# A change to a kernel

A Trainium2 kernel in Tile for eight cores. Each change is traced through the code before it is run; then its result is given, and at the end why.

## The inputs

From the reference program:

~~~python
kernel_name = 'mk_adj_resnorm_d4_adj_r2_c8e243'
~~~

The reference program's inputs, by name, type and shape, before any split over the cores:

~~~text
x: bfloat16 [4096, 64]
adj: bfloat16 [4096, 4096]
L0_gnn_W: bfloat16 [64, 64]
L0_gnn_b: bfloat16 [64]
L1_gnn_W: bfloat16 [64, 128]
L2_gnn_W: bfloat16 [64, 64]
L2_gnn_Theta: bfloat16 [64, 64]
L2_gnn_Wq: bfloat16 [64, 64]
L2_gnn_bq: bfloat16 [64]
L2_gnn_Wv: bfloat16 [64, 64]
L2_gnn_bv: bfloat16 [64]
L3_gnn_weight: bfloat16 [64, 64]
L3_gnn_bias: bfloat16 [64]
~~~

## The kernel

This version passes the check below. Parts that the changes do not touch are left out, as marked.

~~~python
import math
import concourse.bass as bass
from concourse import mybir
from concourse.masks import make_identity
F32 = mybir.dt.float32
BF = mybir.dt.bfloat16
Alu = mybir.AluOpType
Act = mybir.ActivationFunctionType
AX = mybir.AxisListType.X
GROUPS = [list(range(8))]
I16 = mybir.dt.int16
ENG = mybir.EngineType
STEP = 128.0
W_SCALE = 2.0**27
def input_shard_spec():
    return {}
def kernel(tc, ins, outs):
# ... lines 18 to 20 left out
    V, S, G, PE, SY = nc.vector, nc.scalar, nc.gpsimd, nc.tensor, nc.sync
# ... lines 22 to 25 left out
    with contextlib.ExitStack() as st:
        pool = st.enter_context(tc.sbuf_pool(name="sb", bufs=1))
        sm = st.enter_context(tc.sbuf_pool(name="sm", bufs=1))
        pbig = st.enter_context(tc.psum_pool(name="pbig", bufs=2))
        ptr = st.enter_context(tc.psum_pool(name="ptr", bufs=2))
        pmm = st.enter_context(tc.psum_pool(name="pmm", bufs=1))
        psm = st.enter_context(tc.psum_pool(name="psm", bufs=1))
        st.enter_context(tc.manual_schedule(engines={ENG.PE, ENG.DVE, ENG.Activation}))
        def gather(dst, src, pattern="R p f -> S p R f"):
            with tc.collective(replica_groups=GROUPS, shared_outs=[dst], sems=1) as cc:
                (recv,) = cc.sems
                kw = {"rearrange": pattern} if " S" in pattern.split("->")[0] else {"repeat": pattern}
                inc = cc.remote_dma_broadcast_einops(dst, src, remote_sem=recv, **kw)
                cc.wait_inc(recv, inc, acquire=[dst])
# ... lines 40 to 47 left out
        def load_A(t):
            for h in range(2):
                SY.dma_start(
# ... lines 51 to 55 left out
        SY.dma_start(out=xown[:], in_=x[bass.ds(row0, 512), :].rearrange("(t p) f -> p t f", p=128))
        def load(name, shape, src):
            w = pool.tile(shape, BF, name="w_" + name)
            SY.dma_start(out=w[:], in_=src)
            return w
        b0 = load("b0", [128, 64], ins["L0_gnn_b"][:].unsqueeze(0).to_broadcast([128, 64]))
# ... lines 62 to 67 stand in the diff
        def load_B(q):
            SY.dma_start(
                out=B[:, 4 * q : 4 * q + 4, :],
                in_=adj[q * 512 : (q + 1) * 512, bass.ds(row0, 512)].rearrange("(T p) c -> p T c", p=128),
            )
        for q in range(3):
            load_B(q)
# ... lines 75 to 84 stand in the diff
        identf = pool.tile([128, 128], F32, name="identf")
        make_identity(nc, identf[:])
        ones = pool.tile([128, 128], BF, name="ones")
# ... lines 88 to 98 stand in the diff
        V.scalar_tensor_tensor(out=tri[:], in0=ident[:], scalar=100 * STEP, in1=tri[:], op0=Alu.mult, op1=Alu.add)
        uwin = pool.tile([128, 64], BF, name="uwin")
        G.memset(uwin[:, 0:32], 1.0)
        G.memset(uwin[:, 32:64], 0.0)
        xaug = pool.tile([128, 32, 65], BF, name="xaug", tag="asb")
        G.memset(xaug[:, :, 64:65], 1.0)
        AT = pool.tile([128, 32, 512], BF, name="AT")
        HT = pool.tile([128, 32, 512], BF, name="HT")
        p0 = pmm.tile([128, 4, 65], F32, name="p0", tag="mm")
        def flip0(n):
            t, g = n // 4, n % 4
            wide = n % 2 == 0
            tp = (pbig if wide else ptr).tile([128, 8, 128], BF, name="tpw" if wide else "tp", tag="big" if wide else "tr")
            for k in range(8):
                T = g * 8 + k
                PE.transpose(tp[:, k, :], A[t][:, T * 128 : (T + 1) * 128], ident[:])
            dst = AT[:, g * 8 : g * 8 + 8, t * 128 : (t + 1) * 128]
            if n % 5 in (1, 3) and n < 15:
                S.activation(dst, tp[:], Act.Copy)
            else:
                V.tensor_copy(dst, tp[:])
        def agg0(n):
            t, g = n // 4, n % 4
            for T in range(8 * g, 8 * g + 8):
                PE.matmul(p0[:, t, :], lhsT=AT[:, T, t * 128 : (t + 1) * 128], rhs=xaug[:, T, :], start=(T == 0), stop=(T == 31))
        def xT_of(g):
            pt = ptr.tile([128, 8, 128], BF, name="pt", tag="tr")
            for k in range(8):
                T = 16 * g + 2 * k
# ... lines 128 to 131 left out
        def h0_of(g, xT0):
# ... lines 133 to 136 left out
            for a in range(2):
# ... lines 138 to 140 left out
                else:
                    S.activation(dst, ph[:, a * 8 : a * 8 + 8, :], Act.Copy)
        xTs = [xT_of(0), xT_of(1)]
        flip0(0)
        h0_of(0, xTs[0])
        flip0(1)
# ... lines 147 to 202 stand in the diff
                PE.transpose(p[:, t, :], xt[:, t, :], ident[:])
            xT = pool.tile([65, 512], BF, name="xT", tag="rowb")
# ... lines 205 to 231 stand in the diff
            V.tensor_scalar(AT[:, 4 * q : 4 * q + 4, :], AT[:, 4 * q : 4 * q + 4, :], 0.0, None, op0=Alu.not_equal)
        cnt = {}
        def w_count(t):
            if t == 0:
                cnt["p"] = psm.tile([128, 4, 32], F32, name="pcn", tag="sm")
            for T in range(32):
                PE.matmul(cnt["p"][:, t, :], lhsT=AT[:, T, t * 128 : (t + 1) * 128], rhs=uwin[:, 32 - T : 64 - T], start=(T == 0), stop=(T == 31))
            if t == 3:
                cnt["n"] = sm.tile([128, 4, 32], BF, name="cn", tag="xnd")
                S.activation(cnt["n"][:], cnt["p"][:], Act.Copy, scale=-STEP)
        def w_carry():
            pcr = ptr.tile([32, 4, 128], BF, name="pcr", tag="tr")
            for t in range(4):
                PE.transpose(pcr[:, t, :], cnt["n"][:, t, :], ident[:])
            S.activation(car[:].rearrange("a (t i) -> a t i", t=4), pcr[:], Act.Copy)
        w_done = [0]
        def w_fill(n, on_dve=False):
            for T in range(w_done[0], min(w_done[0] + n, 32)):
# ... lines 250 to 256 stand in the diff
            w_done[0] = min(w_done[0] + n, 32)
        Hp = [pool.tile([128, 4096], BF, name=f"Hp{t}") for t in range(4)]
        thv = []
# ... lines 260 to 294 stand in the diff
            V.tensor_scalar(ss[:], ss[:], 1e-16, None, op0=Alu.max)
            S.activation(ss[:], ss[:], Act.Ln)
            nrm = pool.tile([128, 4], F32, name="nrm", tag="nrm")
            S.activation(nrm[:], ss[:], Act.Exp, scale=0.5)
# ... lines 299 to 332 stand in the diff
            xnd = sm.tile([128, 4, 2, 64], BF, name="xnd", tag="xnd")
            for h in range(2):
# ... lines 335 to 341 stand in the diff
            xng = pool.tile([128, 8, 256], BF, name="xng", tag="xng")
            gather(xng[:], xns[:])
            pxf = psm.tile([64, 4, 128], F32, name="pxf", tag="sm")
            for t in range(4):
                PE.transpose(pxf[:, t, :], x[:, t, :], identf[:])
            xTf = sm.tile([64, 512], F32, name="xTf", tag="rowf")
            S.activation(xTf[:], pxf[:].rearrange("f t i -> f (t i)"), Act.Copy)
            q2 = psm.tile([128, 4, 128], F32, name="q2", tag="sm")
            for t in range(4):
# ... lines 351 to 357 stand in the diff
            V.tensor_scalar(asend[:, 32:36], asend[:, 32:36], 1e-16, None, op0=Alu.max)
# ... lines 359 to 365 stand in the diff
                f = sm.tile([128, 4], F32, name="f", tag="f", bufs=2)
                S.activation(f[:], mx[:], Act.Exp, bias=nm[:])
                return nm, f
            def row_sum(f, es):
                fs = sm.tile([128, 4], F32, name="fs", tag="fs", bufs=2)
                tot = sm.tile([128, 1], F32, name="tot", tag="tot", bufs=2)
                V.tensor_tensor_reduce(out=fs[:], in0=f[:], in1=es[:], op0=Alu.mult, op1=Alu.add, scale=1.0, scalar=0.0, accum_out=tot[:])
                return tot
            def chunks(lhs, rhs, place, out_exp, hooks, neg):
# ... lines 375 to 384 left out
                for n in range(16):
# ... lines 386 to 393 left out
                    V.tensor_tensor_reduce(out=hc, in0=pbv, in1=place(A[t][:], c), op0=Alu.mult, op1=Alu.max, scale=1.0, scalar=-3.0e38, accum_out=mx[:, c : c + 1])
                    neg(n, nx[:, c : c + 1], mx[:, c : c + 1])
                    hooks(n, t, c, mx, es, ess, True)
                    S.activation(out_exp(hc), hc, Act.Exp, bias=nx[:, c : c + 1], accum_out=es[:, c : c + 1])
# ... lines 398 to 402 left out
            if it == 0:
                for t in range(4):
                    later.append(lambda t=t: w_count(t))
# ... lines 406 to 412 stand in the diff
                tot = row_sum(rm[t][1], es)
                wb = sm.tile([128, 4], BF, name="wb", tag="wb", bufs=2)
                V.reciprocal(tot[:], tot[:])
                V.tensor_scalar(wb[:], rm[t][1][:], tot[:], None, op0=Alu.mult)
                column_sums(t, wb)
            def att_neg(n, o, i):
                (V if n >= 12 else G).tensor_scalar(o, i, -1.0, None, op0=Alu.mult)
            def att_hooks(n, t=0, c=0, mx=None, es=None, ess=None, early=False):
                if early or n < 0:
# ... lines 422 to 427 stand in the diff
                if c == 1 and t:
# ... lines 429 to 444 stand in the diff
            V.tensor_copy(asend[:, 0:32], pc[:])
            ag = pool.tile([128, 8, 36], F32, name="ag", tag="ag")
            gather(ag[:], asend[:])
            w_fill(1)
# ... lines 449 to 470 stand in the diff
                    for i in range(4):
                        r, a = 2 * q + i // 2, i % 2
                        for h in range(2):
                            T = 4 * r + 2 * h + a
                            PE.matmul(prs[q][64 * h : 64 * h + 64, i, :], lhsT=ident[0:32, T : T + 1].to_broadcast([32, 64]), rhs=cmT[:], start=True, stop=True)
                else:
                    V.tensor_tensor(out=xng[:, 2 * q : 2 * q + 2, :], in0=xng[:, 2 * q : 2 * q + 2, :], in1=prs[q][:].rearrange("p (r a) i -> p r (a i)", a=2), op=Alu.mult)
            prs = {}
            for q in (0, 1):
                mask_cols(q, 0)
                mask_cols(q, 1)
# ... lines 482 to 488 stand in the diff
                    T = g * 8 + k
                    PE.transpose(tp[:, k, :], Hp[t][:, T * 128 : (T + 1) * 128], ident[:])
                dst = HT[:, g * 8 : g * 8 + 8, t * 128 : (t + 1) * 128]
                if t >= 2 and g % 2:
                    V.tensor_copy(dst, tp[:])
                else:
                    S.activation(dst, tp[:], Act.Copy)
            def transposed(t):
                for g in range(4):
                    flip(t, g)
# ... lines 499 to 562 left out
            w_fill(3)
# ... lines 564 to 566 left out
            w_fill(2)
# ... lines 568 to 570 left out
            V.tensor_tensor(out=conn[:, 2:3], in0=conn[:, 2:3], in1=conn2[:], op=Alu.add)
            zs = sm.tile([128, 4], F32, name="zs", tag="zs")
            V.tensor_tensor(out=zs[:], in0=conn[:], in1=nrm[:], op=Alu.mult)
# ... lines 574 to 604 stand in the diff
                    for u in range(2):
                        T = 4 * r + 2 * k + u
                        for t in range(4):
                            PE.matmul(pa[:, r, u, :], lhsT=Hp[t][:, T * 128 : (T + 1) * 128], rhs=Tn[:, t, :], start=(t == 0), stop=(t == 3))
                S.activation(asb[:, k, 0:4, :, 0:64], pa[:, 0:4, :, :], Act.Copy)
                V.tensor_copy(asb[:, k, 4:8, :, 0:64], pa[:, 4:8, :, :])
                gather(ar[:, k, :, :], asb[:, k, :, :, :].rearrange("p r u f -> p r (u f)"), "R p S f -> S p R f")
            def edge_total(k):
                pr2 = psm.tile([128, 2, 65], F32, name="pr2", tag="sm")
                for r in range(8):
                    PE.matmul(pr2[:].rearrange("p u f -> p (u f)"), lhsT=ident[:], rhs=ar[:, k, r, :], start=(r == 0), stop=(r == 7))
# ... lines 616 to 668 stand in the diff
~~~

## The check

Each version is built for the chip and then run in the instruction-level simulator with its race detector on. The run must end, and the outputs must be finite and agree with the reference within bounds. A version can fail by a data race, a semaphore race, a deadlock, NaN or inf, wrong values, a read of memory that it has not written, or a refusal by the build. The simulator fills memory that was never written with NaN and refuses most reads of bytes that still belong to an earlier tile. Tile gives a tile its slot at its first write; tiles of one tag take their slots in the order in which the code first writes them, while other ready work may be reordered; a deadlock over slots is found when the kernel is built.

## Change 1, to the kernel above

~~~diff
--- before.py
+++ after.py
@@ -62,6 +62,8 @@
         W1 = load("W1", [64, 128], ins["L1_gnn_W"][:, :])
         W2 = load("W2", [64, 64], ins["L2_gnn_W"][:, :])
         Th = load("Th", [64, 64], ins["L2_gnn_Theta"][:, :])
+        bvb = load("bvb", [128, 64], ins["L2_gnn_bv"][:].unsqueeze(0).to_broadcast([128, 64]))
+        W3 = load("W3", [64, 64], ins["L3_gnn_weight"][:, :])
         load_A(2)
         load_A(3)
         B = pool.tile([128, 32, 512], BF, name="B")
@@ -75,10 +77,7 @@
         Wq = pool.tile([65, 64], BF, name="w_Wq")
         SY.dma_start(out=Wq[0:64, :], in_=ins["L2_gnn_Wq"][:, :])
         SY.dma_start(out=Wq[64:65, :], in_=ins["L2_gnn_bq"][:].unsqueeze(0))
-        Wv = pool.tile([65, 64], BF, name="w_Wv")
-        SY.dma_start(out=Wv[0:64, :], in_=ins["L2_gnn_Wv"][:, :])
-        SY.dma_start(out=Wv[64:65, :], in_=ins["L2_gnn_bv"][:].unsqueeze(0))
-        W3 = load("W3", [64, 64], ins["L3_gnn_weight"][:, :])
+        Wv = load("Wv", [64, 64], ins["L2_gnn_Wv"][:, :])
         b3 = load("b3", [128, 64], ins["L3_gnn_bias"][:].unsqueeze(0).to_broadcast([128, 64]))
         ident = pool.tile([128, 128], BF, name="ident")
         make_identity(nc, ident[:])
@@ -88,11 +87,13 @@
         G.memset(ones[:], 1.0)
         onesf = pool.tile([128, 128], F32, name="onesf")
         G.memset(onesf[:], 1.0)
-        zer2 = pool.tile([1, 256], BF, name="zer2")
-        G.memset(zer2[:], 0.0)
-        zer = zer2[:, 0:128]
+        zer = pool.tile([1, 128], BF, name="zer")
+        G.memset(zer[:], 0.0)
         epsc = pool.tile([128, 1], F32, name="epsc")
         G.memset(epsc[:], 1e-5)
+        WW = pool.tile([64, 128], F32, name="WW")
+        cen = pool.tile([64, 64], BF, name="cen")
+        V.tensor_scalar(cen[:], ident[0:64, 0:64], -1.0 / 64, None, op0=Alu.add)
         tri = pool.tile([128, 128], BF, name="tri")
         G.memset(tri[:], -STEP)
         G.affine_select(out=tri[:], in_=tri[:], pattern=[[-1, 128]], compare_op=Alu.is_gt, fill=0.0, base=0, channel_multiplier=1)
@@ -147,56 +148,75 @@
         h0_of(1, xTs[1])
         xb = pool.tile([128, 4, 64], F32, name="xb")
         V.tensor_tensor(out=xb[:], in0=xown[:], in1=b0[:].unsqueeze(1).to_broadcast([128, 4, 64]), op=Alu.add)
-        def layernorm(y, name, want_f32=True):
-            sq = sm.tile([128, 4, 64], F32, name="ln_q", tag="ln_q")
-            S.activation(sq[:], y[:], Act.Square)
-            s_ = sm.tile([128, 4], F32, name="ln_s", tag="ln_s")
-            V.tensor_reduce(out=s_[:], in_=y[:], axis=AX, op=Alu.add)
-            v = sm.tile([128, 4], F32, name="ln_v", tag="ln_v")
+        def ln_start(y, k):
+            h = slice(2 * k, 2 * k + 2)
+            sq = sm.tile([128, 2, 64], F32, name="ln_q", tag="ln_q", bufs=2)
+            S.activation(sq[:], y[:, h, :], Act.Square)
+            s_ = sm.tile([128, 2], F32, name="ln_s", tag="ln_s", bufs=2)
+            V.tensor_reduce(out=s_[:], in_=y[:, h, :], axis=AX, op=Alu.add)
+            v = sm.tile([128, 2], F32, name="ln_v", tag="ln_v", bufs=2)
             V.tensor_reduce(out=v[:], in_=sq[:], axis=AX, op=Alu.add)
-            m2 = sm.tile([128, 4], F32, name="ln_m2", tag="ln_m2")
+            m2 = sm.tile([128, 2], F32, name="ln_m2", tag="ln_m2", bufs=2)
             V.scalar_tensor_tensor(out=m2[:], in0=s_[:], scalar=1.0 / 64, in1=s_[:], op0=Alu.mult, op1=Alu.mult)
             V.tensor_tensor(out=v[:], in0=v[:], in1=m2[:], op=Alu.subtract)
+            return s_, v
+        def ln_rstd(v):
             S.activation(v[:], v[:], Act.Ln, bias=epsc[:], scale=1.0 / 64)
             S.activation(v[:], v[:], Act.Exp, scale=-0.5)
-            c = sm.tile([128, 4, 64], F32, name="ln_c", tag="ln_c")
-            V.scalar_tensor_tensor(out=c[:], in0=s_[:].unsqueeze(2).to_broadcast([128, 4, 64]), scalar=-1.0 / 64, in1=y[:], op0=Alu.mult, op1=Alu.add)
-            ob = sm.tile([128, 4, 64], BF, name=name + "b", tag="xs")
-            V.tensor_tensor(out=ob[:], in0=c[:], in1=v[:].unsqueeze(2).to_broadcast([128, 4, 64]), op=Alu.mult)
-            if not want_f32:
-                return ob, None
-            o = pool.tile([128, 4, 64], F32, name=name, tag="x2" if name == "x2" else "xa")
-            V.tensor_tensor(out=o[:], in0=c[:], in1=v[:].unsqueeze(2).to_broadcast([128, 4, 64]), op=Alu.mult)
-            return ob, o
-        for n in range(2, 16):
-            flip0(n)
-            if n >= 4:
-                agg0(n - 4)
-        for n in range(12, 16):
-            agg0(n)
+        def ln_out(out, y, k, s_, v):
+            h = slice(2 * k, 2 * k + 2)
+            c = sm.tile([128, 2, 64], F32, name="ln_c", tag="ln_c", bufs=2)
+            V.scalar_tensor_tensor(out=c[:], in0=s_[:].unsqueeze(2).to_broadcast([128, 2, 64]), scalar=-1.0 / 64, in1=y[:, h, :], op0=Alu.mult, op1=Alu.add)
+            V.tensor_tensor(out=out[:, h, :], in0=c[:], in1=v[:].unsqueeze(2).to_broadcast([128, 2, 64]), op=Alu.mult)
+        def ln_matmul(y, k, fill_y, w, n, after, qp=(pmm, "mm")):
+            h = slice(2 * k, 2 * k + 2)
+            fill_y(k)
+            s_, v = ln_start(y, k)
+            yield
+            tT = psm.tile([64, 2, 128], F32, name="tT", tag="sm")
+            for u in range(2):
+                PE.transpose(tT[:, u, :], y[:, 2 * k + u, :], identf[:])
+            yT = sm.tile([64, 256], BF, name="yT", tag="yT", bufs=2)
+            S.activation(yT[:].rearrange("f (u i) -> f u i", u=2), tT[:], Act.Copy)
+            ln_rstd(v)
+            yield
+            q = qp[0].tile([128, 2, n], F32, name="lnq", tag=qp[1])
+            for u in range(2):
+                PE.matmul(q[:, u, :], lhsT=yT[:, u * 128 : (u + 1) * 128], rhs=w, start=True, stop=True)
+            after(k, q, v)
+            yield s_, v
+        def run(*steps):
+            for z in steps:
+                r = next(z)
+            return r
+        def bc(v):
+            return v[:].unsqueeze(2).to_broadcast([128, 2, 64])
         y = sm.tile([128, 4, 64], F32, name="y", tag="y")
-        V.tensor_tensor(out=y[:], in0=p0[:, :, 0:64], in1=xb[:], op=Alu.add)
         rdeg = pool.tile([128, 4], F32, name="rdeg")
-        V.tensor_scalar(rdeg[:], p0[:, :, 64], 1.0, None, op0=Alu.max)
-        V.reciprocal(rdeg[:], rdeg[:])
-        x1b, x1 = layernorm(y, "x1")
-        tW = psm.tile([64, 5, 64], BF, name="tW", tag="sm")
-        PE.transpose(tW[:, 0, :], W1[:, 0:64], ident[0:64, 0:64])
-        PE.transpose(tW[:, 1, :], W1[:, 64:128], ident[0:64, 0:64])
-        PE.transpose(tW[:, 2, :], W2[:], ident[0:64, 0:64])
-        w1T = pool.tile([64, 2, 64], BF, name="w1T")
-        V.tensor_copy(w1T[:], tW[:, 0:2, :])
-        w2T = pool.tile([64, 64], BF, name="w2T")
-        V.tensor_copy(w2T[:], tW[:, 2, :])
-        prod = psm.tile([64, 64], F32, name="prod", tag="sm")
-        PE.matmul(prod[:], lhsT=w2T[:], rhs=Th[:], start=True, stop=True)
-        WW = pool.tile([64, 128], F32, name="WW")
-        V.tensor_copy(WW[:, 0:64], W2[:])
-        V.tensor_copy(WW[:, 64:128], prod[:])
-        def send(xs):
-            xg = pool.tile([128, 8, 256], BF, name="xg", tag="xg", bufs=1)
-            gather(xg[:], xs[:].rearrange("p t f -> p (t f)"))
-            return xg[:].rearrange("p r (t f) -> p (r t) f", t=4)
+        x1a = sm.tile([128, 4, 64], F32, name="x1a", tag="xnd")
+        w1c = pool.tile([64, 128], BF, name="w1c")
+        wvc = pool.tile([64, 64], BF, name="wvc")
+        w3c = pool.tile([64, 64], BF, name="w3c")
+        def y_0(k):
+            h = slice(2 * k, 2 * k + 2)
+            V.tensor_tensor(out=y[:, h, :], in0=p0[:, h, 0:64], in1=xb[:, h, :], op=Alu.add)
+            V.tensor_scalar(rdeg[:, h], p0[:, h, 64], 1.0, None, op0=Alu.max)
+        def halves(name):
+            xg = pool.tile([128, 2, 8, 128], BF, name=name, tag="xg", bufs=1)
+            return xg
+        def send(xg, k, xs):
+            gather(xg[:, k, :, :], xs[:].rearrange("p u f -> p (u f)"))
+        def rhs_of(xg):
+            return lambda k, r, u: xg[:, k, r, 64 * u : 64 * u + 64]
+        def spmm_tiles(name):
+            return [pbig.tile([128, 2, 512], F32, name=f"{name}{b}", tag="big") for b in range(2)]
+        def spmm(P, lhsT, rhs, k, b):
+            for w in range(2):
+                t = 2 * b + w
+                for r in range(8):
+                    for u in range(2):
+                        T = 4 * r + 2 * k + u
+                        PE.matmul(P[b][:, w, 0:64], lhsT=lhsT[:, T, t * 128 : (t + 1) * 128], rhs=rhs(k, r, u), start=(k == 0 and r + u == 0), stop=(k == 1 and r + u == 8))
         def own_T(xt):
             p = psm.tile([64, 4, 128], BF, name="oT", tag="sm")
             for t in range(4):
@@ -205,27 +225,84 @@
             G.memset(xT[64:65, :], 1.0)
             V.tensor_copy(xT[0:64, :].rearrange("f (t i) -> f t i", t=4), p[:])
             return xT
-        x1T = own_T(x1b)
-        q1 = psm.tile([128, 4, 128], F32, name="q1", tag="sm")
-        for t in range(4):
-            PE.matmul(q1[:, t, :], lhsT=x1T[0:64, t * 128 : (t + 1) * 128], rhs=w1T[:].rearrange("k a f -> k (a f)"), start=True, stop=True)
-        y1s = sm.tile([128, 4, 64], BF, name="y1s", tag="ys")
-        V.tensor_copy(y1s[:], q1[:, :, 64:128])
-        xg = send(y1s)
+        xg1 = halves("xg1")
+        def after_0(k, q, v):
+            ys = sm.tile([128, 2, 64], BF, name="y1s", tag="ys", bufs=2)
+            V.tensor_tensor(out=ys[:], in0=q[:, :, 64:128], in1=bc(v), op=Alu.mult)
+            send(xg1, k, ys)
+            V.tensor_tensor(out=x1a[:, 2 * k : 2 * k + 2, :], in0=q[:, :, 0:64], in1=bc(v), op=Alu.mult)
+        def weight_products():
+            tW = psm.tile([64, 5, 64], BF, name="tW", tag="sm")
+            PE.transpose(tW[:, 0, :], W1[:, 0:64], ident[0:64, 0:64])
+            PE.transpose(tW[:, 1, :], W1[:, 64:128], ident[0:64, 0:64])
+            PE.transpose(tW[:, 2, :], W2[:], ident[0:64, 0:64])
+            wT = pool.tile([64, 3, 64], BF, name="wT")
+            V.tensor_copy(wT[:], tW[:, 0:3, :])
+            prod = psm.tile([64, 5, 64], F32, name="prod", tag="sm")
+            PE.matmul(prod[:, 0, :], lhsT=wT[:, 2, :], rhs=Th[:], start=True, stop=True)
+            PE.matmul(prod[:, 1:3, :], lhsT=cen[:], rhs=wT[:, 0:2, :], start=True, stop=True)
+            PE.matmul(prod[:, 3, :], lhsT=cen[:], rhs=Wv[:], start=True, stop=True)
+            PE.matmul(prod[:, 4, :], lhsT=cen[:], rhs=W3[:], start=True, stop=True)
+            S.activation(WW[:, 0:64], W2[:], Act.Copy)
+            S.activation(w1c[:].rearrange("k (a f) -> k a f", a=2), prod[:, 1:3, :], Act.Copy)
+            V.tensor_copy(WW[:, 64:128], prod[:, 0, :])
+            V.tensor_copy(wvc[:], prod[:, 3, :])
+            V.tensor_copy(w3c[:], prod[:, 4, :])
+        c0 = [ln_matmul(y, k, y_0, w1c[:], 128, after_0, (psm, "sm")) for k in range(2)]
+        x1 = pool.tile([128, 4, 64], F32, name="x1", tag="xa")
+        for n in range(2, 16):
+            flip0(n)
+            if n >= 4:
+                agg0(n - 4)
+            if n == 11:
+                weight_products()
+                run(c0[0])
+            if n == 13:
+                run(c0[0])
+            if n == 15:
+                s0, v0 = run(c0[0])
+        for n in range(12, 16):
+            agg0(n)
+        run(c0[1], c0[1])
+        s1, v1 = run(c0[1])
+        V.reciprocal(rdeg[:], rdeg[:])
+        ln_out(x1, y, 0, s0, v0)
+        ln_out(x1, y, 1, s1, v1)
         for q in range(3, 8):
-            G.tensor_copy(B[0:1, 4 * q, 0:1], xg[0:1, 0, 0:1])
+            G.tensor_copy(B[0:1, 4 * q, 0:1], xg1[0:1, 1, 0, 0:1])
             load_B(q)
-        x1a = sm.tile([128, 4, 64], F32, name="x1a", tag="xnd")
-        S.activation(x1a[:], q1[:, :, 0:64], Act.Copy)
-        p1 = pmm.tile([128, 4, 64], F32, name="p1", tag="mm")
-        for t in range(4):
-            for T in range(32):
-                PE.matmul(p1[:, t, :], lhsT=AT[:, T, t * 128 : (t + 1) * 128], rhs=xg[:, T, :], start=(T == 0), stop=(T == 31))
-        y = sm.tile([128, 4, 64], F32, name="y1", tag="y")
-        V.tensor_tensor(out=y[:], in0=p1[:], in1=rdeg[:].unsqueeze(2).to_broadcast([128, 4, 64]), op=Alu.mult)
-        V.tensor_tensor(out=y[:], in0=y[:], in1=x1a[:], op=Alu.add)
-        V.scalar_tensor_tensor(out=y[:], in0=y[:], scalar=0.0, in1=x1[:], op0=Alu.max, op1=Alu.add)
-        x2b, x2 = layernorm(y, "x2")
+        yl = sm.tile([128, 4, 64], F32, name="y1", tag="y")
+        def y_1(k):
+            h = slice(2 * k, 2 * k + 2)
+            V.tensor_tensor(out=yl[:, h, :], in0=P1[k][:, :, 0:64], in1=rdeg[:, h].unsqueeze(2).to_broadcast([128, 2, 64]), op=Alu.mult)
+            V.tensor_tensor(out=yl[:, h, :], in0=yl[:, h, :], in1=x1a[:, h, :], op=Alu.add)
+            V.scalar_tensor_tensor(out=yl[:, h, :], in0=yl[:, h, :], scalar=0.0, in1=x1[:, h, :], op0=Alu.max, op1=Alu.add)
+        xgv = None
+        def after_1(k, q, v):
+            vs = sm.tile([128, 2, 64], BF, name="vs", tag="ys", bufs=2)
+            tmp = sm.tile([128, 2, 64], F32, name="vt", tag="ln_c", bufs=2)
+            V.tensor_tensor(out=tmp[:], in0=q[:], in1=bc(v), op=Alu.mult)
+            V.tensor_tensor(out=vs[:], in0=tmp[:], in1=bvb[:].unsqueeze(1).to_broadcast([128, 2, 64]), op=Alu.add)
+            send(xgv, k, vs)
+        P1 = spmm_tiles("p1")
+        c1 = [ln_matmul(yl, k, y_1, wvc[:], 64, after_1) for k in range(2)]
+        r1 = rhs_of(xg1)
+        spmm(P1, AT, r1, 0, 0)
+        spmm(P1, AT, r1, 0, 1)
+        spmm(P1, AT, r1, 1, 0)
+        run(c1[0])
+        spmm(P1, AT, r1, 1, 1)
+        xgv = halves("xgv")
+        run(c1[0])
+        run(c1[1])
+        s0, v0 = run(c1[0])
+        run(c1[1])
+        s1, v1 = run(c1[1])
+        x2 = pool.tile([128, 4, 64], F32, name="x2", tag="x2")
+        ln_out(x2, yl, 0, s0, v0)
+        ln_out(x2, yl, 1, s1, v1)
+        x2b = sm.tile([128, 4, 64], BF, name="x2b", tag="xs")
+        V.tensor_copy(x2b[:], x2[:])
         ATi = AT[:].bitcast(I16)
         car = pool.tile([32, 512], BF, name="car")
         def w_mask(q):
@@ -250,7 +327,7 @@
                 pk = ptr.tile([128, 512], F32, name="pk", tag="tr")
                 PE.matmul(pk[:], lhsT=tri[:], rhs=AT[:, T, :], start=True, stop=False)
                 PE.matmul(pk[:], lhsT=ident[0:32, T : T + 1].to_broadcast([32, 128]), rhs=car[:], start=False, stop=True)
-                if on_dve and T % 2:
+                if on_dve and (on_dve > 1 or T % 2):
                     V.tensor_scalar(ATi[:, T, :], pk[:], 0.0, None, op0=Alu.max)
                 else:
                     S.activation(ATi[:, T, :], pk[:], Act.Relu)
@@ -260,35 +337,28 @@
         for it in range(2):
             th = 0.000244 + (1.0 - math.exp(-0.1 * it)) * (0.0003 - 0.000244)
             thv.append(th)
-        def allmax(src):
+        def allmax(src, scale, mid=None):
             m = sm.tile([128, 1], F32, name="am", tag="am")
             V.tensor_reduce(out=m[:], in_=src, axis=AX, op=Alu.max)
             p = psm.tile([1, 128], F32, name="amp", tag="sm")
             PE.transpose(p[:], m[:], identf[:])
             m1 = sm.tile([1, 1], F32, name="am1", tag="am1")
             V.tensor_reduce(out=m1[:], in_=p[:], axis=AX, op=Alu.max, negate=True)
-            p2 = psm.tile([128, 1], F32, name="amp2", tag="sm")
+            p2 = pmm.tile([128, 1], F32, name="amp2", tag="mm")
             PE.matmul(p2[:], lhsT=onesf[0:1, :], rhs=m1[:], start=True, stop=True)
             r = sm.tile([128, 1], F32, name="amr", tag="amr")
-            V.tensor_copy(r[:], p2[:])
+            V.tensor_scalar(r[:], p2[:], scale, None, op0=Alu.mult)
             return r
         x, xbf = x2, x2b
         for it in range(2):
             th = 0.000244 + (1.0 - math.exp(-0.1 * it)) * (0.0003 - 0.000244)
-            xT = own_T(xbf)
-            tht = pool.tile([128, 128], F32, name="tht", tag="tht")
-            G.memset(tht[:], th)
-            pv = psm.tile([128, 4, 64], F32, name="pv", tag="sm")
-            for t in range(4):
-                PE.matmul(pv[:, t, :], lhsT=xT[:, t * 128 : (t + 1) * 128], rhs=Wv[:], start=True, stop=True)
-            vs = sm.tile([128, 4, 64], BF, name="vs", tag="ys")
-            V.tensor_copy(vs[:], pv[:])
-            xg = send(vs)
+            if it == 0:
+                xT = own_T(x2b)
             pq = psm.tile([64, 512], F32, name="pq", tag="sm")
             PE.matmul(pq[:], lhsT=Wq[:], rhs=xT[:], start=True, stop=True)
             QT = sm.tile([64, 512], BF, name="QT", tag="QT")
             S.activation(QT[:], pq[:], Act.Copy, scale=0.125)
-            sq = sm.tile([128, 4, 64], F32, name="sqx", tag="ln_q")
+            sq = sm.tile([128, 4, 64], F32, name="sqx", tag="y")
             S.activation(sq[:], x[:], Act.Square)
             ss = sm.tile([128, 4], F32, name="ss", tag="ss")
             V.tensor_reduce(out=ss[:], in_=sq[:], axis=AX, op=Alu.add)
@@ -299,34 +369,45 @@
             rin = sm.tile([128, 4], F32, name="rin", tag="rin")
             V.tensor_scalar(rin[:], nrm[:], 1e-8, None, op0=Alu.max)
             V.reciprocal(rin[:], rin[:])
-            xn = sm.tile([128, 2, 2, 64], BF, name="xn", tag="xn")
+            xn = sm.tile([128, 2, 2, 64], BF, name="xn", tag="yT", bufs=2)
             for h in range(2):
                 V.tensor_tensor(out=xn[:, :, h, :], in0=x[:, 2 * h : 2 * h + 2, :], in1=rin[:, 2 * h : 2 * h + 2].unsqueeze(2).to_broadcast([128, 2, 64]), op=Alu.mult)
             efs = pool.tile([64, 512], BF, name="efs", tag="efs")
+            gtg = pool.tile([64, 2, 8, 256], BF, name="gtg", tag="G8")
             ges = [None] * 4
+            pgs = [pbig.tile([128, 2, 512], F32, name=f"pg{b}", tag="big") for b in range(2)]
+            def edge_features(k, cb):
+                for r in range(8):
+                    for u in range(2):
+                        PE.matmul(pgs[cb // 2][:, cb % 2, 0:64], lhsT=B[:, 4 * r + 2 * k + u, cb * 128 : (cb + 1) * 128], rhs=xgv[:, k, r, 64 * u : 64 * u + 64], start=(k == 0 and r + u == 0), stop=(k == 1 and r + u == 8))
+            def ef_copy(cb):
+                ges[cb] = sm.tile([128, 64], BF, name="ge", tag="ge", bufs=2)
+                V.tensor_copy(ges[cb][:], pgs[cb // 2][:, cb % 2, 0:64])
             def ef_T(cb):
                 pe2 = ptr.tile([64, 128], BF, name="pe2", tag="tr")
                 PE.transpose(pe2[:], ges[cb][:], ident[:])
                 V.tensor_copy(efs[:, cb * 128 : (cb + 1) * 128], pe2[:])
-            if it == 0:
-                w_mask(0)
-                w_mask(1)
-            else:
-                w_fill(4)
+                if cb % 2:
+                    gather(gtg[:, cb // 2, :, :], efs[:, (cb - 1) * 128 : (cb + 1) * 128])
+            if it == 1:
+                w_fill(2, True)
             for cb in range(4):
-                pg = pbig.tile([128, 64], F32, name="pg", tag="big")
-                for T in range(32):
-                    PE.matmul(pg[:], lhsT=B[:, T, cb * 128 : (cb + 1) * 128], rhs=xg[:, T, :], start=(T == 0), stop=(T == 31))
-                if cb:
-                    ef_T(cb - 1)
-                ges[cb] = sm.tile([128, 64], BF, name="ge", tag="ge")
-                V.tensor_copy(ges[cb][:], pg[:])
-                if it == 0 and cb < 3:
-                    w_mask(2 + 2 * cb)
-                    w_mask(3 + 2 * cb)
+                edge_features(0, cb)
+                if it == 0:
+                    w_mask(2 * cb)
+                    w_mask(2 * cb + 1)
+            edge_features(1, 0)
+            ef_copy(0)
+            edge_features(1, 1)
+            ef_copy(1)
+            ef_T(0)
+            edge_features(1, 2)
+            ef_T(1)
+            ef_copy(2)
+            edge_features(1, 3)
+            ef_copy(3)
+            ef_T(2)
             ef_T(3)
-            gtg = pool.tile([64, 8, 512], BF, name="gtg", tag="G8")
-            gather(gtg[:], efs[:])
             pn = ptr.tile([128, 6, 128], BF, name="pn", tag="tr")
             for a in range(2):
                 PE.transpose(pn[:, a, :], xn[:, a, :, :].rearrange("p h f -> p (h f)"), ident[:])
@@ -335,7 +416,7 @@
                 V.tensor_copy(xnd[:, 2 * h : 2 * h + 2, :, :], xn[:, :, h, :].unsqueeze(2).to_broadcast([128, 2, 2, 64]))
             for t in range(4):
                 PE.transpose(pn[:, 2 + t, :], xnd[:, t, :, :].rearrange("p d f -> p (d f)"), ident[:])
-            xns = sm.tile([128, 256], BF, name="xns", tag="xns")
+            xns = sm.tile([128, 256], BF, name="xns", tag="yT", bufs=2)
             V.tensor_copy(xns[:].rearrange("p (a i) -> p a i", a=2), pn[:, 0:2, :])
             xno = sm.tile([128, 512], BF, name="xno", tag="xno")
             V.tensor_copy(xno[:].rearrange("p (a i) -> p a i", a=4), pn[:, 2:6, :])
@@ -351,7 +432,7 @@
                 PE.matmul(q2[:, t, :], lhsT=xTf[:, t * 128 : (t + 1) * 128], rhs=WW[:], start=True, stop=True)
             T0 = pool.tile([128, 4, 64], F32, name="T0", tag="T0")
             S.activation(T0[:], q2[:, :, 64:128], Act.Copy)
-            xw = sm.tile([128, 4, 64], F32, name="xw", tag="ln_c")
+            xw = sm.tile([128, 4, 64], F32, name="xw", tag="y")
             S.activation(xw[:], q2[:, :, 0:64], Act.Square)
             asend = sm.tile([128, 36], F32, name="asend", tag="asend")
             V.tensor_reduce(out=asend[:, 32:36], in_=xw[:], axis=AX, op=Alu.add)
@@ -359,7 +440,7 @@
             S.activation(asend[:, 32:36], asend[:, 32:36], Act.Ln)
             S.activation(asend[:, 32:36], asend[:, 32:36], Act.Exp, scale=0.5)
             pc = pmm.tile([128, 32], F32, name="pc", tag="mm")
-            PE.matmul(pc[:], lhsT=zer, rhs=zer[:, 0:32], start=True, stop=False)
+            PE.matmul(pc[:], lhsT=zer[:], rhs=zer[:, 0:32], start=True, stop=False)
             def row_max(mx):
                 nm = sm.tile([128, 1], F32, name="nm", tag="nm", bufs=2)
                 V.tensor_reduce(out=nm[:], in_=mx[:], axis=AX, op=Alu.max, negate=True)
@@ -406,7 +487,7 @@
             def column_sums(t, w):
                 def part(q):
                     for T in range(8 * q, 8 * q + 8):
-                        PE.matmul(pc[:, T : T + 1], lhsT=Hp[t][:, T * 128 : (T + 1) * 128], rhs=w[:, q : q + 1], start=False, stop=(t == 3 and T == 31))
+                        PE.matmul(pc[:, T : T + 1], lhsT=Hp[t][:, T * 128 : (T + 1) * 128], rhs=w[:, 2 * (T % 4 // 2) + T // 16 : 2 * (T % 4 // 2) + T // 16 + 1], start=False, stop=(t == 3 and T == 31))
                 for q in range(4):
                     later.append(lambda q=q: part(q))
             def weights(t, es):
@@ -422,6 +503,8 @@
                     return
                 if later:
                     later.pop(0)()
+                if it == 0 and n == 6:
+                    w_carry()
                 if c == 3:
                     rm[t] = row_max(mx)
                     rm["es3"] = es
@@ -429,16 +512,13 @@
                     weights(t - 1, ess[t - 1])
             chunks(
                 lambda t, c: QT[:, t * 128 : (t + 1) * 128],
-                lambda c, h: gtg[:, 2 * c + h, :],
-                lambda z, c: z[:, c * 1024 : (c + 1) * 1024],
+                lambda c, h: gtg[:, c // 2, 4 * (c % 2) + 2 * h : 4 * (c % 2) + 2 * h + 2, :],
+                lambda z, c: z.rearrange("p (r c) -> p r c", c=512)[:, 4 * (c % 2) : 4 * (c % 2) + 4, 256 * (c // 2) : 256 * (c // 2) + 256],
                 lambda hc: hc,
                 att_hooks,
                 att_neg,
             )
-            if it == 0:
-                w_carry()
-            else:
-                w_fill(2, True)
+            w_fill(2, 2)
             weights(3, rm["es3"])
             for z in later:
                 z()
@@ -449,22 +529,21 @@
             imp = sm.tile([128, 8, 4], F32, name="imp", tag="imp")
             V.tensor_reduce(out=imp[:].rearrange("p r t -> p (r t)"), in_=ag[:, :, 0:32].rearrange("p r c -> p c r"), axis=AX, op=Alu.add)
             V.scalar_tensor_tensor(out=imp[:], in0=imp[:], scalar=1.0 / 4096, in1=ag[:, :, 32:36], op0=Alu.mult, op1=Alu.add)
-            V.tensor_scalar(imp[:], imp[:], 0.5, None, op0=Alu.mult)
-            impT = psm.tile([32, 128], F32, name="impT", tag="sm")
+            impT = ptr.tile([32, 128], F32, name="impT", tag="tr")
             PE.transpose(impT[:], imp[:].rearrange("p r t -> p (r t)"), identf[:])
-            iT = sm.tile([32, 128], F32, name="iT", tag="QT")
-            S.activation(iT[:], impT[:], Act.Copy)
-            nmx = allmax(imp[:].rearrange("p r t -> p (r t)"))
+            nmx = allmax(imp[:].rearrange("p r t -> p (r t)"), 0.5)
+            w_fill(1)
             ei = sm.tile([128, 32], F32, name="ei", tag="ei")
             eis = sm.tile([128, 1], F32, name="eis", tag="eis")
-            S.activation(ei[:], imp[:].rearrange("p r t -> p (r t)"), Act.Exp, bias=nmx[:], accum_out=eis[:])
-            S.activation(iT[:], iT[:], Act.Exp, bias=nmx[0:32, :])
+            S.activation(ei[:], imp[:].rearrange("p r t -> p (r t)"), Act.Exp, bias=nmx[:], scale=0.5, accum_out=eis[:])
+            iT = sm.tile([32, 128], F32, name="iT", tag="QT")
+            S.activation(iT[:], impT[:], Act.Exp, bias=nmx[0:32, :], scale=0.5)
             pS = psm.tile([128, 1], F32, name="pS", tag="sm")
-            PE.matmul(pS[:], lhsT=tht[:], rhs=eis[:], start=True, stop=True)
+            PE.matmul(pS[:], lhsT=onesf[:], rhs=eis[:], start=True, stop=True)
             cmT = sm.tile([32, 128], BF, name="cmT", tag="cmT")
-            V.tensor_scalar(cmT[:], iT[:], pS[0:32, :], None, op0=Alu.is_ge)
+            V.tensor_scalar(cmT[:], iT[:], 1.0 / th, pS[0:32, :], op0=Alu.mult, op1=Alu.is_ge)
             cm = sm.tile([128, 32], F32, name="cm", tag="cm")
-            V.tensor_scalar(cm[:], ei[:], pS[:], None, op0=Alu.is_ge)
+            V.tensor_scalar(cm[:], ei[:], 1.0 / th, pS[:], op0=Alu.mult, op1=Alu.is_ge)
             def mask_cols(q, part):
                 if part == 0:
                     prs[q] = ptr.tile([128, 4, 128], F32, name="pr", tag="tr")
@@ -482,7 +561,7 @@
             toff = sm.tile([128, 4], F32, name="toff", tag="toff")
             conn = pool.tile([128, 4], F32, name="conn", tag="conn")
             acc = pmm.tile([128, 36], F32, name="acc", tag="mm")
-            PE.matmul(acc[:], lhsT=zer, rhs=zer[:, 0:36], start=True, stop=False)
+            PE.matmul(acc[:], lhsT=zer[:], rhs=zer[:, 0:36], start=True, stop=False)
             def flip(t, g):
                 tp = ptr.tile([128, 8, 128], BF, name="tp", tag="tr")
                 for k in range(8):
@@ -574,31 +653,32 @@
             zg = pool.tile([128, 8, 4], F32, name="zg", tag="zg")
             gather(zg[:], zs[:])
             column_degrees(3)
-            flip(2, 0)
-            flip(2, 1)
-            asb = pool.tile([128, 2, 8, 2, 65], BF, name="asb", tag="asb")
-            for k in range(2):
-                V.tensor_copy(asb[:, k, :, :, 64], acc[:, 0:32].rearrange("p (r t) -> p r t", t=4)[:, :, 2 * k : 2 * k + 2])
+            w_fill(1)
             dv = pool.tile([128, 4], F32, name="dv", tag="dv")
             V.tensor_scalar(dv[:], conn[:], 1e-6, None, op0=Alu.max)
             S.activation(dv[:], dv[:], Act.Ln)
             S.activation(dv[:], dv[:], Act.Exp, scale=-0.5)
             fac = sm.tile([128, 4], F32, name="fac", tag="fac")
             V.scalar_tensor_tensor(out=fac[:], in0=conn[:], scalar=0.0, in1=dv[:], op0=Alu.is_gt, op1=Alu.mult)
-            nz = allmax(zg[:].rearrange("p r t -> p (r t)"))
+            V.scalar_tensor_tensor(out=fac[:], in0=toff[:], scalar=1.0, in1=fac[:], op0=Alu.is_lt, op1=Alu.mult)
+            V.tensor_tensor(out=T0[:], in0=T0[:], in1=fac[:].unsqueeze(2).to_broadcast([128, 4, 64]), op=Alu.mult)
+            nz = allmax(zg[:].rearrange("p r t -> p (r t)"), 1.0)
             ez = sm.tile([128, 32], F32, name="ez", tag="ei")
             ezs = sm.tile([128, 1], F32, name="ezs", tag="ezs")
             S.activation(ez[:], zg[:].rearrange("p r t -> p (r t)"), Act.Exp, bias=nz[:], accum_out=ezs[:])
             eo = sm.tile([128, 4], F32, name="eo", tag="eo")
             S.activation(eo[:], zs[:], Act.Exp, bias=nz[:])
             pZ = psm.tile([128, 1], F32, name="pZ", tag="sm")
-            PE.matmul(pZ[:], lhsT=tht[:], rhs=ezs[:], start=True, stop=True)
-            V.scalar_tensor_tensor(out=fac[:], in0=eo[:], scalar=pZ[:], in1=fac[:], op0=Alu.is_ge, op1=Alu.mult)
-            V.scalar_tensor_tensor(out=fac[:], in0=toff[:], scalar=1.0, in1=fac[:], op0=Alu.is_lt, op1=Alu.mult)
-            Tn = sm.tile([128, 4, 64], BF, name="Tn", tag="ys")
-            V.tensor_tensor(out=Tn[:], in0=T0[:], in1=fac[:].unsqueeze(2).to_broadcast([128, 4, 64]), op=Alu.mult)
+            PE.matmul(pZ[:], lhsT=onesf[:], rhs=ezs[:], start=True, stop=True)
+            nmask = sm.tile([128, 4], F32, name="nmask", tag="nmask")
+            V.tensor_scalar(nmask[:], eo[:], 1.0 / th, pZ[:], op0=Alu.mult, op1=Alu.is_ge)
+            Tn = sm.tile([128, 4, 64], BF, name="Tn", tag="xs")
+            V.tensor_tensor(out=Tn[:], in0=T0[:], in1=nmask[:].unsqueeze(2).to_broadcast([128, 4, 64]), op=Alu.mult)
+            asb = pool.tile([128, 2, 8, 2, 65], BF, name="asb", tag="asb")
+            for k in range(2):
+                V.tensor_copy(asb[:, k, :, :, 64], acc[:, 0:32].rearrange("p (r t) -> p r t", t=4)[:, :, 2 * k : 2 * k + 2])
             ar = pool.tile([128, 2, 8, 130], BF, name="ar", tag="G8")
-            agg = pool.tile([128, 2, 8, 128], BF, name="agg", tag="xg", bufs=1)
+            agg = halves("agg")
             def edge_sums(k):
                 pa = pbig.tile([128, 8, 2, 64], F32, name="pa", tag="big")
                 for r in range(8):
@@ -616,53 +696,93 @@
                 de = sm.tile([128, 2], F32, name="de", tag="de", bufs=2)
                 V.tensor_scalar(de[:], pr2[:, :, 64], 1e-6, None, op0=Alu.max)
                 V.reciprocal(de[:], de[:])
-                an = sm.tile([128, 2, 64], BF, name="an", tag="an", bufs=2)
+                an = sm.tile([128, 2, 64], BF, name="an", tag="ys", bufs=2)
                 V.tensor_tensor(out=an[:], in0=pr2[:, :, 0:64], in1=de[:].unsqueeze(2).to_broadcast([128, 2, 64]), op=Alu.mult)
                 gather(agg[:, k, :, :], an[:].rearrange("p u f -> p (u f)"))
-            def messages(k):
-                for t in range(4):
-                    for r in range(8):
-                        for u in range(2):
-                            T = 4 * r + 2 * k + u
-                            PE.matmul(pm2[:, t, :], lhsT=HT[:, T, t * 128 : (t + 1) * 128], rhs=agg[:, k, r, 64 * u : 64 * u + 64], start=False, stop=(k == 1 and t == 3 and r == 7 and u == 1))
             edge_sums(0)
             edge_sums(1)
-            pm2 = pmm.tile([128, 4, 64], F32, name="pm2", tag="mm")
-            PE.matmul(pm2[:].rearrange("p t f -> p (t f)"), lhsT=zer, rhs=zer2[:], start=True, stop=False)
             edge_total(0)
+            flip(2, 0)
+            flip(2, 1)
+            edge_total(1)
             flip(2, 2)
             flip(2, 3)
-            edge_total(1)
             transposed(3)
-            messages(0)
+            PM = spmm_tiles("pm")
+            ra = rhs_of(agg)
+            spmm(PM, HT, ra, 0, 0)
+            spmm(PM, HT, ra, 0, 1)
             w_fill(1)
-            messages(1)
-            xmb = None
+            spmm(PM, HT, ra, 1, 0)
+            def relu_dv(out, k):
+                V.scalar_tensor_tensor(out=out, in0=PM[k][:, :, 0:64], scalar=0.0, in1=dv[:, 2 * k : 2 * k + 2].unsqueeze(2).to_broadcast([128, 2, 64]), op0=Alu.max, op1=Alu.mult)
+            xn_ = pool.tile([128, 4, 64], F32, name="xmsg", tag="xmsg")
             if it == 0:
                 xmb = sm.tile([128, 4, 64], BF, name="xmb", tag="xs")
-                V.scalar_tensor_tensor(out=xmb[:], in0=pm2[:], scalar=0.0, in1=dv[:].unsqueeze(2).to_broadcast([128, 4, 64]), op0=Alu.max, op1=Alu.mult)
-            xn_ = pool.tile([128, 4, 64], F32, name="xmsg", tag="xmsg")
-            V.scalar_tensor_tensor(out=xn_[:], in0=pm2[:], scalar=0.0, in1=dv[:].unsqueeze(2).to_broadcast([128, 4, 64]), op0=Alu.max, op1=Alu.mult)
-            x, xbf = xn_, xmb
-        y = sm.tile([128, 4, 64], F32, name="y2", tag="y")
-        V.tensor_tensor(out=y[:], in0=x2[:], in1=x[:], op=Alu.add)
-        w_fill(4)
-        x3b, x3 = layernorm(y, "x3")
-        x3T = own_T(x3b)
-        ps3 = psm.tile([128, 4, 64], F32, name="ps3", tag="sm")
-        for t in range(4):
-            PE.matmul(ps3[:, t, :], lhsT=x3T[0:64, t * 128 : (t + 1) * 128], rhs=W3[:], start=True, stop=True)
-        s3s = sm.tile([128, 4, 64], BF, name="s3s", tag="ys")
-        V.tensor_copy(s3s[:], ps3[:])
-        xg = send(s3s)
-        w_fill(32)
+                xT = pool.tile([65, 512], BF, name="xT", tag="rowb")
+                G.memset(xT[64:65, :], 1.0)
+                xgv = halves("xgv")
+                def v_first(k):
+                    relu_dv(xmb[:, 2 * k : 2 * k + 2, :], k)
+                def v_T(k):
+                    oT = psm.tile([64, 2, 128], BF, name="oT2", tag="sm")
+                    for u in range(2):
+                        PE.transpose(oT[:, u, :], xmb[:, 2 * k + u, :], ident[:])
+                    V.tensor_copy(xT[0:64, 256 * k : 256 * k + 256].rearrange("f (u i) -> f u i", u=2), oT[:])
+                def v_send(k):
+                    pv = pmm.tile([128, 2, 64], F32, name="pv", tag="mm")
+                    for u in range(2):
+                        PE.matmul(pv[:, u, :], lhsT=xT[0:64, 256 * k + 128 * u : 256 * k + 128 * u + 128], rhs=Wv[:], start=True, stop=True)
+                    vs = sm.tile([128, 2, 64], BF, name="vs", tag="ys", bufs=2)
+                    V.tensor_tensor(out=vs[:], in0=pv[:], in1=bvb[:].unsqueeze(1).to_broadcast([128, 2, 64]), op=Alu.add)
+                    send(xgv, k, vs)
+                v_first(0)
+                spmm(PM, HT, ra, 1, 1)
+                v_T(0)
+                v_first(1)
+                v_send(0)
+                v_T(1)
+                v_send(1)
+                relu_dv(xn_[:, 0:2, :], 0)
+                relu_dv(xn_[:, 2:4, :], 1)
+                x = xn_
+        y3 = sm.tile([128, 4, 64], F32, name="y2", tag="y")
+        def y_2(k):
+            h = slice(2 * k, 2 * k + 2)
+            relu_dv(xn_[:, h, :], k)
+            V.tensor_tensor(out=y3[:, h, :], in0=xn_[:, h, :], in1=x2[:, h, :], op=Alu.add)
+        xg3 = halves("xg3")
+        def after_2(k, q, v):
+            ss3 = sm.tile([128, 2, 64], BF, name="s3s", tag="ys", bufs=2)
+            V.tensor_tensor(out=ss3[:], in0=q[:], in1=bc(v), op=Alu.mult)
+            send(xg3, k, ss3)
+        c2 = [ln_matmul(y3, k, y_2, w3c[:], 64, after_2) for k in range(2)]
+        run(c2[0])
+        spmm(PM, HT, ra, 1, 1)
+        run(c2[0])
+        run(c2[1])
+        s0, v0 = run(c2[0])
+        run(c2[1])
+        w_fill(2)
+        s1, v1 = run(c2[1])
+        w_fill(32, True)
+        x3 = pool.tile([128, 4, 64], F32, name="x3", tag="xa")
+        ln_out(x3, y3, 0, s0, v0)
+        ln_out(x3, y3, 1, s1, v1)
         V.tensor_tensor(out=xb[:], in0=x3[:], in1=b3[:].unsqueeze(1).to_broadcast([128, 4, 64]), op=Alu.add)
-        p3 = pmm.tile([128, 4, 64], F32, name="p3", tag="mm")
-        for t in range(4):
-            for T in range(32):
-                PE.matmul(p3[:, t, :], lhsT=AT[:, T, t * 128 : (t + 1) * 128], rhs=xg[:, T, :], start=(T == 0), stop=(T == 31))
-        y = sm.tile([128, 4, 64], F32, name="y3", tag="y")
-        V.scalar_tensor_tensor(out=y[:], in0=p3[:], scalar=W_SCALE, in1=xb[:], op0=Alu.mult, op1=Alu.add)
-        x4b, _ = layernorm(y, "x4", want_f32=False)
-        xf = send(x4b)
-        SY.dma_start(out=out[:, :].rearrange("(T p) f -> p T f", p=128), in_=xf)
+        P3 = spmm_tiles("p3")
+        r3 = rhs_of(xg3)
+        spmm(P3, AT, r3, 0, 0)
+        spmm(P3, AT, r3, 0, 1)
+        xg4 = halves("xg4")
+        y4 = sm.tile([128, 4, 64], F32, name="y3", tag="y")
+        x4 = sm.tile([128, 4, 64], BF, name="x4", tag="xs")
+        for k in range(2):
+            spmm(P3, AT, r3, 1, k)
+            h = slice(2 * k, 2 * k + 2)
+            V.scalar_tensor_tensor(out=y4[:, h, :], in0=P3[k][:, :, 0:64], scalar=W_SCALE, in1=xb[:, h, :], op0=Alu.mult, op1=Alu.add)
+            s_, v_ = ln_start(y4, k)
+            ln_rstd(v_)
+            ln_out(x4, y4, k, s_, v_)
+            gather(xg4[:, k, :, :], x4[:, h, :].rearrange("p u f -> p (u f)"))
+            SY.dma_start(out=out[:, :].rearrange("(r k u p) f -> k p r u f", r=8, k=2, u=2)[k], in_=xg4[:, k, :, :].rearrange("p r (u f) -> p r u f", u=2))
~~~

### Trace

1. The diff in order.
 - Loads: `bvb` and `W3` move earlier; `Wv` becomes [64,64].
 - Constants: `zer` becomes its own [1,128] tile; `WW` moves; `cen` is new.
 - Layernorm: split into `ln_start`, `ln_rstd`, `ln_out` and the generator `ln_matmul`. Tags ln_q/s/v/m2/c, `yT` and `ys` have bufs=2; `tT` is on psm "sm".
 - Gathers: split in halves on tag "xg". `spmm` uses two "big" tiles of two banks each.
 - `weight_products`: folds centring into `w1c`, `wvc`, `w3c`.
 - `allmax`: `amp2` moves from psm "sm" to pmm "mm" and a scale is added.
 - Attention: `gtg` becomes [64,2,8,256] with new chunk placement and `column_sums` index; `w_carry` goes to hook n == 6.
 - Importance: `impT` goes to ptr; 0.5 and `1.0 / th` are folded in.
 - Node mask: T0 is scaled early, `nmask` is new, and `asb` with its copies of `acc` goes below the second `allmax`.
 - Tail: `PM`, `xmb`, `c2`, `P3`, `xg4` and an output DMA in halves.

2. Is the folded layernorm equal? `cen` is ident − 1/64, symmetric; 0.984375 and −0.015625 are exact in bf16. `prod[:, 1:3, :]` is cen @ wT, and `after_0` multiplies by rstd, so (y@cen@W)·rstd equals the normalised product. Wv's bias returns through `bvb`, loaded at the top. Every `prod` slice lies within 1280 bytes of one bank, and each start=True group is one matmul. This closes.

3. Does the first use of `p0` come too early? At n=11, `agg0(7)` (t=1, g=3) has been issued, so columns t=0,1 are complete before `y_0(0)`. n=12 issues `agg0(8)` with start=True in the same bank. That clears bits, not data, and the two finished groups add nothing more. `y_0(1)` follows `agg0(15)`. `rdeg` is filled in halves, and the reciprocal comes after both. Closed.

4. `spmm` groups: start is at k=0, r=0, u=0; stop is at k=1, r=7, u=1 (sum 8, reached once). Each w writes its own 2 KiB bank, so an open group meets no other start. The Trainium skill's PSUM page says a first matmul clears its whole bank on the quadrants written; bank separation answers that. T = 4r+2k+u covers 0, 1, 4, 5, … 29 for k=0 and 2, 3, … 31 for k=1. Closed.

5. Chunk indices: for c=0, ranks 0–3 and half 0; c=1, ranks 4–7 and half 0; c=3, ranks 4–7 and half 1. `place` selects the same ranks and `256 * (c // 2)`. For `column_sums`, T=0 gives w column 0, T=16 gives 1, T=2 gives 2, T=31 gives 3. These agree. How `pbv` is shaped is in left-out lines.

6. `w_carry` at n == 6: the four `w_count` entries head `later`, and each late hook pops one, so `cn` should be written by n=3. `w_mask` covers 0..7 across four cb trips. This closes as far as the printed hooks show.

7. "xg", bufs=1, after `xall`: xg1, xgv, agg, xgv, xg3, xg4. The first `xgv` send sits in the third step of `c1[0]`, after `spmm(P1, AT, r1, 1, 1)`, so the last read of xg1 is ahead of it. xg3's first send is after `spmm(PM, HT, ra, 1, 1)`. "xs": x2b, Tn, xmb, Tn, x4, each last read before the next first write. The ln tags hold two live halves and are freed by `ln_out` before the next pair. Closed.

8. pmm "mm" has one slot: `pmm = st.enter_context(tc.psum_pool(name="pmm", bufs=1))`, and no tile of that tag overrides bufs. Its tiles in one iteration, by first write: `pc`, `amp2` (first `allmax`), `acc`, `amp2` (second `allmax`), and in it=0 `pv`.
 First `allmax`: `pc` was last read by `V.tensor_copy(asend[:, 0:32], pc[:])`, ahead in code. The slot is free, and r is read out before `PE.matmul(acc[:], lhsT=zer[:], ...)`. No trouble there.

9. Second `allmax`: does `acc` still hold the slot? `acc` is written through `column_degrees(3)`. Its last printed readers are
 `V.tensor_copy(asb[:, k, :, :, 64], acc[:, 0:32]...)` for k = 0, 1.
 In the old code these stood before `nz = allmax(...)`, and `p2` was on psm. Now they stand after `Tn`, below `allmax`. So `PE.matmul(p2[:], lhsT=onesf[0:1, :], rhs=m1[:], ...)` asks for the only "mm" slot while `acc` still has two readers to come.

10. Can those readers run first? They are on VectorE, and `tc.manual_schedule(engines={ENG.PE, ENG.DVE, ENG.Activation})` keeps that engine in code order. The order is: reduce m, reduce m1, `V.tensor_scalar(r[:], p2[:], scale, ...)`, `nmask`, `Tn`, then the two `acc` copies. The r instruction reads p2, so it needs the p2 matmul; that matmul needs the slot of `acc`; the slot needs the copies; the copies stand behind r on the same engine. Data adds a second path: `nmask` needs `pZ`, which needs `ezs`, which needs `nz`. The cycle is closed, already in it=0.
 Could another slot serve? ptr and psm are other pools; bufs is 1. Could `acc` have been released already? A release depends on all accessors of the tile, and the copies name `acc` itself. No line reopens it.

11. Remaining places: `impT` holds one ptr slot while `w_fill(1)` takes the other, and ACT's pk reader precedes its iT read, so that passes. `xT` in it=0 gets row 64 by memset and rows 0–63 from `v_T` before `pq` of it=1. `relu_dv` fills `xn_` in halves before x is read. The output view "(r k u p) f -> k p r u f" matches `xg4[:, k]`.

12. Weighing: steps 2–7 and 11 leave nothing certain against the change. Steps 9–10 give a slot cycle that does not depend on timing and arises before any output can be judged. The forecast is a deadlock on pmm "mm" between `acc` and `amp2`, found when the kernel is built.

Verdict before the run: it deadlocks (chance of passing: 4 in 100).

### Result

The version deadlocked.

~~~text
concourse.bass_interp.DeadlockException: Deadlock detected!
Tile amp2_2091 (needed by I-2092, InstMatmult from kernel.py::348) is waiting for a slot of tag 'mm' of pool 'pmm' (bufs=1); all of that tag's slots are held by acc_1565.
If the tiles on a line above must be live at the same time, raise bufs= for their tag or give some of them another tag.
Core 0, ins I-2094, InstTensorScalarPtr from kernel.py::350 deadlocked waiting for instruction I-2092, InstMatmult from kernel.py::348 to complete in instruction I-2094
Core 0, ins I-2097, InstActivation from kernel.py::668 deadlocked waiting for instruction I-2094, InstTensorScalarPtr from kernel.py::350 to complete in instruction I-2097
Core 0, ins I-2099, InstActivation from kernel.py::670 deadlocked waiting for instruction I-2094, InstTensorScalarPtr from kernel.py::350 to complete in instruction I-2099
Core 0, ins I-2099, InstActivation from kernel.py::670 deadlocked waiting for instruction I-2097, InstActivation from kernel.py::668 to start in instruction I-2099
Core 0, ins I-2101, InstMatmult from kernel.py::672 deadlocked waiting for instruction I-2097, InstActivation from kernel.py::668 to complete in instruction I-2101
Core 0, ins I-2101, InstMatmult from kernel.py::672 deadlocked waiting for instruction I-2092, InstMatmult from kernel.py::348 to start in instruction I-2101
Core 0, ins I-2103, InstTensorScalarPtr from kernel.py::674 deadlocked waiting for instruction I-2099, InstActivation from kernel.py::670 to complete in instruction I-2103
Core 0, ins I-2103, InstTensorScalarPtr from kernel.py::674 deadlocked waiting for instruction I-2101, InstMatmult from kernel.py::672 to complete in instruction I-2103
Core 0, ins I-2103, InstTensorScalarPtr from kernel.py::674 deadlocked waiting for instruction I-2094, InstTensorScalarPtr from kernel.py::350 to start in instruction I-2103
Core 0, ins I-2105, InstTensorTensor from kernels/tile_own_
~~~

## Trying a fix

Steps 9 and 10 found this fault: I-2092 at line 348 is the second `allmax`'s p2 matmul, `amp2_2091` waits on `acc_1565`, and I-2094 at line 350 is the VectorE scale ahead of the late `asb` copies. The message is cut after I-2103. Copying before `allmax` keeps the `amp2` move.

~~~diff
--- before.py
+++ after.py
@@ -663,4 +663,7 @@
             V.scalar_tensor_tensor(out=fac[:], in0=toff[:], scalar=1.0, in1=fac[:], op0=Alu.is_lt, op1=Alu.mult)
             V.tensor_tensor(out=T0[:], in0=T0[:], in1=fac[:].unsqueeze(2).to_broadcast([128, 4, 64]), op=Alu.mult)
+            asb = pool.tile([128, 2, 8, 2, 65], BF, name="asb", tag="asb")
+            for k in range(2):
+                V.tensor_copy(asb[:, k, :, :, 64], acc[:, 0:32].rearrange("p (r t) -> p r t", t=4)[:, :, 2 * k : 2 * k + 2])
             nz = allmax(zg[:].rearrange("p r t -> p (r t)"), 1.0)
             ez = sm.tile([128, 32], F32, name="ez", tag="ei")
@@ -675,7 +678,4 @@
             Tn = sm.tile([128, 4, 64], BF, name="Tn", tag="xs")
             V.tensor_tensor(out=Tn[:], in0=T0[:], in1=nmask[:].unsqueeze(2).to_broadcast([128, 4, 64]), op=Alu.mult)
-            asb = pool.tile([128, 2, 8, 2, 65], BF, name="asb", tag="asb")
-            for k in range(2):
-                V.tensor_copy(asb[:, k, :, :, 64], acc[:, 0:32].rearrange("p (r t) -> p r t", t=4)[:, :, 2 * k : 2 * k + 2])
             ar = pool.tile([128, 2, 8, 130], BF, name="ar", tag="G8")
             agg = halves("agg")
~~~

Both `acc` readers now precede the r instruction on VectorE, so the one "mm" slot frees without needing `amp2`. No tile or byte is added, and `asb` takes its slot after `xaug` or the previous gathers are done. The tail could hide a second fault: the first `xg4` gather needs the slot of `xg3` while `spmm(P3, AT, r3, 1, 1)` is still ahead, but that matmul does not wait on the gather. A pass is likely. Chance of passing: 82 in 100.

The patched version was refused by the build.

~~~text
ValueError: Unable to balance aps with more than 3 dims for APs out and xg4_4213 with shapes [128, 8, 2, 64] and [128, 16, 1, 64]; aps [[64, 128], [32768, 8], [8192, 2], [1, 64]] and [[2048, 128], [64, 16], [1, 1], [1, 64]]
Generated at kernel.py:788
ant_traceback:   File "test.py", line 546, in test_kernel
_ret = kernel(tc, ins, outs)
File "kernel.py", line 788, in kernel
SY.dma_start(out=out[:, :].rearrange("(r k u p) f -> k p r u f", r=8, k=2, u=2)[k], in_=xg4[:, k, :, :].rearrange("p r (u f) -> p r u f", u=2))
[cut]
~~~

### A second try, on top of the first

The first cause held: the "mm" deadlock over `acc` is gone. A second fault that it hid now shows. At line 788, the output DMA, the build must balance two access patterns and takes no more than three dims. The `out` side [128, 8, 2, 64] has steps 64, 32768, 8192, 1: p, r, u, f. One u is 128 rows of 64, so 8192; one r is four such blocks, so 32768. Between them lies k, so r and u cannot merge and four dims remain. On `xg4_4213` they do merge into 16 steps of 64. Change 1 set it off by sending each half k alone. The halves can stay if each DMA carries one u: both sides are then [128, 8, 64]. No other printed DMA splits r and u this way. The message is cut after line 788.

~~~diff
--- before.py
+++ after.py
@@ -786,3 +786,4 @@
             ln_out(x4, y4, k, s_, v_)
             gather(xg4[:, k, :, :], x4[:, h, :].rearrange("p u f -> p (u f)"))
-            SY.dma_start(out=out[:, :].rearrange("(r k u p) f -> k p r u f", r=8, k=2, u=2)[k], in_=xg4[:, k, :, :].rearrange("p r (u f) -> p r u f", u=2))
+            for u in range(2):
+                SY.dma_start(out=out[:, :].rearrange("(r k u p) f -> k u p r f", r=8, k=2, u=2)[k][u], in_=xg4[:, k, :, 64 * u : 64 * u + 64])
~~~

Each DMA now has steps 64, 32768, 1 on `out` and 2048, 128, 1 on `xg4`, three dims each. Four DMAs of 128 × 8 × 64 elements cover all 4096 × 64 once, at T = 4r + 2k + u as before. Line 788 is the last statement. The open risk is scheduling or simulation, above all the `xg4` gather beside the last reads of `xg3`, and values through left-out lines. Chance of passing: 80 in 100.

The patched version passed the check.

The last run confirms both repairs together on the build and the simulator; the patched version was not run on a chip. The patch cures the deadlock and the refused DMA. It gives up the later place of the `asb` copies and sends each half of the output as two DMAs. Putting `amp2` back on psm "sm" would also open the cycle and let the copies stay late. "Both `acc` readers" counts printed lines only.

## Why change 1 failed

A pool tag with one slot passes to its next tile only when all accessors of the present tile are done, and `manual_schedule` keeps VectorE in code order. Before the change `amp2` lay in `psm` and the copies stood above the second `allmax`; either fact alone kept the cycle open.

The second rule is in the build's message: the two sides of a DMA must balance within three dims. Before the change the output went out in one DMA, with all 32 blocks of 128 rows as a single dim `T` of even step, so both sides had three dims.

On a chip. The build stops while the instructions are being ordered, so no program exists and nothing reaches a chip.

The trace in hindsight. The forecast was right for the failing version: steps 9 and 10 decided it, and the first message confirms the tile, the tag, the pool and the holder.

Step 11 holds in that the output view and `xg4[:, k]` name matching elements, but it does not count the dims of that DMA. So step 12's "leave nothing certain against the change" is false: the build refuses that statement once the deadlock is mended.

Step 8's list holds for one iteration as far as the code is printed; outside the loop `p0` and the `lnq` tiles of `c1` and `c2` take "mm" too. This does not touch the cycle. Step 7 is false in "The ln tags hold two live halves and are freed by `ln_out`": `vt` also takes tag `ln_c` in `after_1`, and `ln_q` is never read by `ln_out`; its last reader is the second reduce in `ln_start`. Its "xg" list also leaves out the `agg` of it=1, which comes between the second `xgv` and `xg3`. Step 1 is false in saying that `bvb` moves earlier: only `W3` moves, and `bvb` is a new tile. None of these slips touches either fault.

Step 5 says that the shape of `pbv` is in left-out lines, and step 6 also leans on left-out hook calls. The patched version passed with both as they were.

To carry over. When a change moves a tile to a tag whose slots may all be held, or moves the last use of a holder of such a tag later, check that this use does not wait, by the code order of an engine or by data, directly or through other instructions, for an instruction that needs the new tile. When it cuts a DMA into parts, count the dims that remain on each side as well as the elements.
